# A change to a kernel

A Trainium2 kernel in raw Bass. Each change is traced through the code before it is run; then its result is given, and at the end why.

## The inputs

From the reference program:

~~~python
kernel_name = 'mk_adj_preln_d2_adj_r2_a67b18'
~~~

The reference program's inputs, by name, type and shape:

~~~text
x: float32 [4096, 128]
adj: float32 [4096, 4096]
L0_gnn_embed: float32 [128, 128]
L0_gnn_layer: float32 [256, 128]
L0_gnn_embed_bias: float32 [128]
L0_gnn_layer_bias: float32 [128]
L1_gnn_beta1: float32 [1]
L1_gnn_beta2: float32 [1]
~~~

## The kernel

This version passes the check below. Parts that the changes do not touch are left out, as marked.

~~~python
import numpy as np
import concourse.bass as bass
import concourse.mybir as mybir
from collections import namedtuple
from contextlib import ExitStack
def build(nc, x, adj, adj_t, embed, layer, embed_bias, layer_bias, beta1, beta2, out):
    f32, f16, b16, i32 = mybir.dt.float32, mybir.dt.float16, mybir.dt.bfloat16, mybir.dt.int32
    ACT, ALU, AX = mybir.ActivationFunctionType, mybir.AluOpType, mybir.AxisListType
    ts, ds = bass.ts, bass.ds
    N, F = out.shape
    P = 128
    NB = N // P
    CH = 512
    CB = CH // P
    NC = N // CH
    TB = 4
    NT = NB // TB
# ... lines 18 to 21 left out
    AW = 2 * F + 1
    XP = 4
    EPS, MAX_TANH, LN_EPS, NORM_EPS, LEAK = 1e-7, 1.0 - 1e-6, 1e-5, 1e-12, 0.3
    TINY = 1e-30
    FS = 256.0
# ... lines 27 to 39 left out
    with ctx:
        def sb(name, shape, dt=f32):
            return ctx.enter_context(nc.sbuf_tensor(name, shape, dt))
        def sem(name):
            return ctx.enter_context(nc.semaphore(name))
# ... lines 45 to 47 left out
        x_sb = sb("x_sb", [P, NB, F])
# ... lines 49 to 54 left out
        h1_sb = set1[:, NB * F:2 * NB * F].rearrange("p (b f) -> p b f", f=F)
# ... lines 56 to 59 left out
        src = [src0, set1_h[:, 2 * N:2 * N + NB * AW].rearrange("p (b w) -> p b w", w=AW)]
# ... lines 61 to 77 left out
        t1 = sb("t1", [P, CB, F])
        t2 = sb("t2", [P, CB, F])
        t3 = sb("t3", [P, CB, F])
        rows_x, rows_n = ([t, h_all[:, (1 + MR) * HW + j * CB * F:(1 + MR) * HW + (j + 1) * CB * F]
                           .rearrange("p (b f) -> p b f", f=F)] for j, t in ((0, t1[:, :, :]), (1, t3[:, :, :])))
        at_sb = accs[:, :, :].rearrange("p b w -> p (b w)")[:, 0:CH]
        at_sq = accs[:, :, :].rearrange("p b w -> p (b w)")[:, CH:2 * CH]
# ... lines 85 to 88 left out
        lb = sb("lb", [P, F])
        bsq = sb("bsq", [P, F])
        y2 = sb("y2", [P, 2])
# ... lines 92 to 109 left out
        small = sb("small", [P, 16, NB])
        hh = sb("hh", [P, NB])
# ... lines 112 to 114 left out
        stats = sb("stats", [P, NB, 6])
        mean_var = sb("mean_var", [P, NB, 2])
# ... lines 117 to 119 left out
        acc_ps = ctx.enter_context(nc.psum_tensor("acc_ps", [P, CB, 512], f32))
        g_ps = [s_ps[:, i, 0:CH].rearrange("p (b f) -> p b f", f=F) for i in range(2)]
        h1_ps = [s_ps[:, i // 2, ts(i % 2, CH)].rearrange("p (b f) -> p b f", f=F) for i in range(4)]
        gb_ps = acc_ps[:, 0, 0:NB]
        w_ps = s_ps[:, 0, 0:CH].rearrange("p (b f) -> p b f", f=F)
        xt_ps = s_ps[:, 1, 0:CH]
        ht_ps = [acc_ps[:, 2 + i, :] for i in range(2)]
        n_ps = acc_ps[:, 2, 0:CB]
        w_last_ps = acc_ps[:, 3, :].rearrange("p (b f) -> p b f", f=F)
        xt_before_ps = xt_ps
        columns_ps = s_ps[:, 0, ds((SB - 1) * CH, CH)]
        columns = t2[:, :, :].rearrange("p b f -> p (b f)")
        score_ps = s_ps[:, 0, :]
        turn_ps = s_ps[:, 1, :].rearrange("p (b j) -> p b j", b=CB)
        own_ps = acc_ps[:, 0:2, 0:2 * PW]
        mir_ps = acc_ps[:, 2:4, 0:2 * PW]
        sums_all_ps = acc_ps[:, 0, 2 * PW:3 * PW]
        slot_ps = s_ps[:, 0, 0:CH]
        early_ps = acc_ps[:, 1, 0:AW]
# ... lines 139 to 142 left out
        tile_in = [sem(f"tile_in{k}") for k in range(NT)]
        agg_tiles = sem("agg_tiles")
        vec = sem("vec")
        asked = sem("asked")
        told = sem("told")
# ... lines 148 to 161 left out
        at_ready = sem("at_ready")
        w_done = sem("w_done")
        w_read = sem("w_read")
        xn_ready = [sem(f"xn_ready{i}") for i in range(2)]
        xt_done = [sem(f"xt_done{i}") for i in range(2)]
# ... lines 167 to 172 stand in the diff
        ph_done = [sem(f"ph_done{i}") for i in range(2)]
        pl_done = [sem(f"pl_done{i}") for i in range(2)]
        pl_early = sem("pl_early")
        pv_done = [sem(f"pv_done{i}") for i in range(2)]
        acc_out = [sem(f"acc_out{i}") for i in range(2)]
# ... lines 178 to 218 left out
        class Chain:
            def __init__(self, eng, s):
                self.eng, self.s, self.base, self.n = eng, s, 0, 0
            def __call__(self, ins):
                ins.then_inc(self.s, 1)
                self.n += 1
                self.eng.wait_ge(self.s, self.base + self.n)
        Half = namedtuple("Half", "la a b h n off pair row own_tile mir_tile")
        Row = namedtuple("Row", "la a first last")
# ... lines 228 to 238 left out
                        off = off_count[0] if b > a else None
                        off_count[0] += b > a
                        half.append(Half(la, a, b, h, len(half), off, off // 2 if b > a else None, la * NC + a,
                                         own_tile, own_tile + 1))
        NH = len(half)
# ... lines 244 to 250 stand in the diff
        SUMS_AT_OF = {4: (0, 1), 5: (2,), 6: (3,), 7: (4,), 8: (5,), 14: (6,), SUMS_AT: (7,)}
        def tile_wait(eng, q):
            eng.wait_ge(tile_in[q % AR], 16 * (NC + q // AR + 1))
        def at(n):
# ... lines 255 to 261 stand in the diff
        @block.sync
        def _(sp):
            for i in range(XP):
                sp.dma_start(x_sb[:, ts(i, NB // XP), :], x_v[:, ts(i, NB // XP), :]).then_inc(x_in[i], 16)
            def load(k, c):
                sp.dma_start(ring[:, k, :, :], adj_tiles[k, c, :, :, :]).then_inc(tile_in[k], 16)
            for k in range(NT):
                load(k, 0)
            with sp.Fori(1, NC) as c:
                for k in range(NT):
                    sp.wait_ge(agg_tiles, (c - 1) * NT + (k + 1))
                    load(k, c)
            def pair_tiles():
                for q, (k, c, _, _) in enumerate(tile_of):
                    if q < AR:
                        sp.wait_ge(agg_tiles, (NC - 1) * NT + (q + 1))
# ... lines 278 to 285 left out
            def all_tiles():
                for la in range(2):
                    for k in range(NT):
                        if la == 0:
                            sp.wait_ge(agg_tiles, (NC - 1) * NT + (k + 1))
# ... lines 291 to 293 left out
                    with sp.Fori(1, NC) as c:
                        for k in range(NT):
# ... lines 296 to 303 left out
        def _(pool):
# ... lines 305 to 310 left out
            pool.affine_select(out=ident[:, :], in_=ident[:, :], compare_op=ALU.not_equal, fill=1.0,
                               base=0, pattern=[[-1, P]], channel_multiplier=1).then_inc(consts_made, 1)
            pool.wait_ge(consts_made, 6)
            pool.memset(tiny[ds(QP, QP), :], 0.0).then_inc(consts_made, 1)
            pool.wait_ge(consts_made, 7)
            pool.wait_ge(h1_done, NC)
            pool.memset(src[0][:, :, 2 * F:AW], FS).then_inc(consts_made, 1)
            pool.wait_ge(xn_ready[0], NC)
            pool.wait_ge(agg_tiles, NC * NT)
            pool.memset(src[1][:, :, 2 * F:AW], FS).then_inc(consts_made, 1)
# ... lines 321 to 333 left out
            with pool.Fori(0, NC) as c:
                pool.wait_ge(out_ready, c + 1)
                pool.dma_start(out_v[:, ds(c * CB, CB), :], x_sb[:, ds(c * CB, CB), :]).then_inc(stored, 16)
            pool.wait_ge(stored, 16 * NC)
        @block.tensor
        def _(pe):
# ... lines 340 to 369 left out
            def layer_product(w_ps):
# ... lines 371 to 375 left out
                last.then_inc(w_done, 1)
# ... lines 377 to 380 left out
            def aggregate(c, parity, prev, prev2):
                agg = acc_ps[:, parity, :]
                for k in range(NT):
                    pe.wait_ge(tile_in[k], 16 * c + 16)
                    if prev2 and k == 0:
                        pe.wait_ge(at_ready, c - 1)
# ... lines 387 to 392 left out
                    last.then_inc(agg_tiles, 1)
                    if prev and k == 0:
                        pe.wait_ge(at_ready, c)
                        wait(pe, w_read, c - 1)
                        layer_product(w_ps)
                    if prev2 and k == 3:
                        pe.wait_ge(xn_ready[0], c - 1)
# ... lines 400 to 411 left out
            def last_products():
                pe.wait_ge(at_ready, NC)
                layer_product(w_last_ps)
            def before_last_columns():
                pe.wait_ge(xn_ready[0], NC - 1)
# ... lines 417 to 461 left out
            def chunk(la, c, first):
# ... lines 463 to 474 left out
                elif la == 0:
                    pe.wait_ge(xn_ready[1], c)
# ... lines 477 to 483 left out
            def shifted_attention(la):
                if la == 0:
# ... lines 486 to 488 left out
                    pe.wait_ge(xn_ready[0], NC)
# ... lines 490 to 499 left out
                if la == 0:
# ... lines 501 to 503 left out
                    pe.wait_ge(xn_ready[1], NC)
# ... lines 505 to 531 left out
            def mirrored_sum(x):
                pe.wait_ge(mir_made, x.off + 1)
                wait(pe, flushed, x.pair)
                if x.off == 0:
                    pe.wait_ge(w_read, NC)
# ... lines 537 to 584 left out
            def columns_turned(n):
                la, c = turned_at[n]
                rows = rows_n[c % 2] if la else t3
                pe.wait_ge(xn_ready[la], c + 1)
# ... lines 589 to 613 left out
            pe.wait_ge(w_read, NC - 1)
# ... lines 615 to 623 left out
        def _(act):
# ... lines 625 to 627 left out
            for dst, s in ((w1[:, F:2 * F], layer[0:F, :]), (w2[:, :], layer[F:2 * F, :]),
                           (lb[:, :], layer_bias.rearrange("(a f) -> a f", a=1).to_broadcast([P, F])),
# ... lines 630 to 632 left out
            asks = [0, 0]
            def on(func, dst, s, **kw):
                asks[1] += 1
                act.wait_ge(asked, asks[0] + asks[1])
                nc.scalar.activation(dst, s, func, **kw).then_inc(told, 1)
            def log_terms(z, plus, minus):
                on(ACT.Ln, plus, z, bias=1.0)
                on(ACT.Ln, minus, z, bias=1.0, scale=-1.0)
            def sm(i, w):
                return small[:, i, 0:w]
            def relu(r):
                act.wait_ge(xs_ready, r + 1)
                nc.scalar.activation(h_sb[:, ts(r, CB), :], scr_b[:, ts(r, CB), :], ACT.Relu).then_inc(h_ready, 1)
            def g_out(r):
                act.wait_ge(g_done, r + 1)
                for b in range(CB):
                    q = r * CB + b
                    nc.scalar.activation(h1_sb[:, q, :], g_ps[r % 2][:, b, :], ACT.Square,
                                         accum_out=small[:, 10, q:q + 1])
                nc.scalar.activation(scr_a[:, ts(r, CB), :], g_ps[r % 2], ACT.Copy).then_inc(g_copied, 1)
            def h1_out(r):
# ... lines 654 to 656 left out
                nc.scalar.activation(h1_sb[:, ts(r, CB), :], h1_ps[r % 4], ACT.Copy).then_inc(h1_copied, 1)
            relu(0)
            for r in range(NC):
# ... lines 660 to 662 left out
                nc.scalar.activation(ht_sb[:, ds(r * CH, CH)], ht_ps[r % 2], ACT.Copy).then_inc(ht_copied, 1)
# ... lines 664 to 666 left out
            log_terms(sm(4, NB), sm(5, NB), sm(6, NB))
            on(ACT.Tanh, sm(5, NB), sm(4, NB))
            for r in range(NC // 2):
                h1_out(r)
            log_terms(sm(4, NB), sm(5, NB), sm(6, NB))
            for r in range(NC // 2, NC):
                h1_out(r)
            start = asks[1]
# ... lines 675 to 682 stand in the diff
                else:
# ... lines 684 to 709 stand in the diff
                turn(c2 * 2, 0, False)
                turn(c2 * 2 + 1, 1, False)
            turn(NC - 2, 0, False)
            asks_gnn = start + NC * ASKS_CHUNK
            def exps(la, c, t):
                act.wait_ge(clamped[la], c * NS + (t + 1))
                nc.scalar.activation(e_ring[:, t % ER, :], e_ring[:, t % ER, :], ACT.Exp,
                                     bias=p_log[:, 0:1]).then_inc(exp_done[la], 1)
            def p_hi(la, c, t):
                act.wait_ge(mask_done[la], c * NS + (t + 1))
                wait(act, pv_done[la], c * NS + (t + 1 - LAG))
                nc.scalar.activation(ph_ring[:, t % LAG, :], m_ring[:, t % LAG, :], ACT.Copy)\
                    .then_inc(ph_done[la], 1)
            def sums_leave(la, c):
                act.wait_ge(pv_done[la], c * NS + NS)
                nc.scalar.activation(sums_in, acc_ps[:, :, 0:PW], ACT.Copy).then_inc(acc_out[la], 1)
            def ask_of(la, c, n):
                act.wait_ge(asked, c * ASKS_ROWS[la] + (asks_la[la] + n + 1))
            def averages(la, c):
                ask_of(la, c, 0)
                for b in range(CB):
                    last = nc.scalar.activation(t1[:, b, :], sums_in[:, b, 0:F], ACT.Copy, scale=small[:, 0, b:b + 1])
                last.then_inc(told, 1)
            def squares(c):
                ask_of(0, c, 1)
                for b in range(CB):
                    last = nc.scalar.activation(t2[:, b, :], t1[:, b, :], ACT.Square,
                                                accum_out=small[:, 2, b:b + 1])
                last.then_inc(told, 1)
            def rows_hi(c):
                nc.scalar.activation(src[1][:, ds(c * CB, CB), F:2 * F], t1[:, :, :], ACT.Copy, scale=FS)\
                    .then_inc(told, 1)
            def normalised(c):
                ask_of(0, c, 2)
                for b in range(CB):
                    last = nc.scalar.activation(t3[:, b, :], t1[:, b, :], ACT.Copy, scale=small[:, 1, b:b + 1])
                last.then_inc(xn_ready[1], 1)
            def column_sums_leave(la, part, ps):
                act.wait_ge(sums_done[la], part + 1)
                nc.scalar.activation(col_sums[:, part, :], ps, ACT.Copy).then_inc(sums_out[la], 1)
            def chunk(la, c, first):
                for t in range(NS):
                    if la == 0 and not first and t == NS - 1:
                        split_columns(1, c - 1, slot_ps)
                    exps(la, c, t)
                    if la == 0 and not first and t == NS - 3:
                        normalised(c - 1)
                    if not first and t == LAG - 2:
# ... lines 758 to 760 left out
                    elif not first:
                        p_hi(la, c - 1, NS - 1)
                    if not first and t == LAG:
                        averages(la, c - 1)
                    if la == 0 and not first and t == LAG + 4:
# ... lines 766 to 770 left out
            def shifted_attention(la):
# ... lines 772 to 781 left out
                if la == 0:
                    squares(NC - 1)
# ... lines 784 to 786 left out
                    split_columns(1, NC - 1, slot_ps)
            def raise_scores(x):
                act.wait_ge(scored, x.n + 1)
                wait(act, own_added, x.n + 1 - VR)
                nc.scalar.activation(values[x.n % VR], score_ps, ACT.Exp, bias=beta_bias[:, x.la:x.la + 1],
                                     scale=beta_scale[:, x.la:x.la + 1]).then_inc(raised, 1)
            def high_halves(x):
# ... lines 794 to 798 left out
                nc.scalar.activation(halves(words[x.n % WR])[:, WORD_HI, :], values[x.n % VR], ACT.Copy)\
                    .then_inc(hi_made, 1)
            def first_flush(x):
# ... lines 802 to 804 left out
                nc.scalar.activation(mirror_sums[:, ds(x.b * CB, CB), :].rearrange("p (k b) w -> p k (b w)", k=2),
                                     mir_ps, ACT.Copy).then_inc(flushed, 1)
            def first_total(i):
                act.wait_ge(row_summed, i + 1)
                wait(act, inverse_made, i)
                nc.scalar.activation(sums_in.rearrange("p (k b) w -> p k (b w)", k=2), own_ps, ACT.Copy)\
                    .then_inc(total_made, 1)
            def row_averages(i):
                act.wait_ge(inverse_made, i + 1)
                for b in range(CB):
                    last = nc.scalar.activation(rows_x[i % 2][:, b, :], sums_in[:, b, 0:F], ACT.Copy,
                                                scale=fin[:, i % 2, 0, b:b + 1])
                last.then_inc(averaged, 1)
            def row_squares(i):
                act.wait_ge(leaked, i + 1)
                wait(act, xt_done[1], i - 1)
                for b in range(CB):
                    last = nc.scalar.activation(rows_n[i % 2][:, b, :], rows_x[i % 2][:, b, :], ACT.Square,
                                                accum_out=fin[:, i % 2, 1, b:b + 1])
                last.then_inc(squared, 1)
                nc.scalar.activation(src[1][:, ds(i * CB, CB), F:2 * F], rows_x[i % 2], ACT.Copy, scale=FS)\
                    .then_inc(src_hi, 1)
            def row_normalised(i):
                act.wait_ge(scale_made, i + 1)
                for b in range(CB):
                    last = nc.scalar.activation(rows_n[i % 2][:, b, :], rows_x[i % 2][:, b, :], ACT.Copy,
                                                scale=fin[:, i % 2, 2, b:b + 1])
                last.then_inc(xn_ready[1], 1)
            def columns_leave(n):
                la, c = turned_at[n]
# ... lines 835 to 840 stand in the diff
                act.wait_ge(columns_out, columns_before[n] + 1)
                nc.scalar.activation(xt[la][:, 0, ds(c * CH, CH)], columns, ACT.Copy).then_inc(xt_hi[la], 1)
            def slot(n):
                if n % LAYER == SUMS_AT + 1:
                    la = n // LAYER
# ... lines 846 to 848 left out
                    nc.scalar.activation(sums_all, sums_all_ps, ACT.Copy).then_inc(sums_copied, 1)
                    act.wait_ge(sums_copied, la + 1)
                    nc.scalar.activation(sums_parts, sums_all, ACT.Copy).then_inc(sums_split, 1)
# ... lines 852 to 867 left out
                if i is not None and i < NC:
                    row_squares(i)
                i = row_ending.get(n - 9)
                if i is not None and i < NC:
                    row_normalised(i)
# ... lines 873 to 879 stand in the diff
            act.wait_ge(flags, 1)
            with act.If(act.value_load(beta_big[0:1, 0:1]) == 0):
                pairs()
            with act.Else():
                for la in range(2):
                    shifted_attention(la)
        @block.vector
        def _(dve):
            step = Chain(dve, vec)
            answers, asks = [0, 0], [0]
            V = nc.vector
            def ask(ins, n=1):
                ins.then_inc(asked, n)
                asks[0] += n
                dve.wait_ge(asked, answers[0] + asks[0])
            def answered(n=1):
                answers[1] += n
                dve.wait_ge(told, answers[0] + answers[1])
            def sm(i, w):
                return small[:, i, 0:w]
            def total(dst, s):
                step(V.tensor_reduce(dst, s, axis=AX.X, op=ALU.add))
            def inv_sqrt(y, v, t):
                step(V.tensor_scalar(y.bitcast(i32), v.bitcast(i32), 1, None, ALU.logical_shift_right))
                step(V.tensor_scalar(y.bitcast(i32), y.bitcast(i32), -1.0, float(0x5F3759DF), ALU.mult, ALU.add))
                for _ in range(3):
                    step(V.tensor_tensor(t, y, y, ALU.mult))
                    step(V.scalar_tensor_tensor(t, t, -0.5, v, ALU.mult, ALU.mult))
                    step(V.scalar_tensor_tensor(y, t, 1.5, y, ALU.add, ALU.mult))
            def norm(n, rn, squares, eps, w):
                v, t = sm(14, w), sm(15, w)
                step(V.tensor_scalar(v, squares, TINY, None, ALU.max))
                inv_sqrt(rn, v, t)
# ... lines 913 to 919 stand in the diff
                step(V.tensor_scalar(s, u, 1.0 / 13, None, ALU.mult))
# ... lines 921 to 926 stand in the diff
                step(V.tensor_scalar(u, z, SERIES, None, ALU.is_lt))
# ... lines 928 to 939 stand in the diff
                step(V.tensor_tensor(x2, al, al, ALU.mult))
                V.tensor_scalar(xy, xy, 2.0, 1.0, ALU.mult, ALU.add)
                step(V.tensor_tensor(x2, x2, ww, ALU.mult))
                step(V.scalar_tensor_tensor(den, x2, y, xy, ALU.mult, ALU.add))
                step(V.tensor_scalar(den, den, EPS, None, ALU.max))
                V.scalar_tensor_tensor(xy, xy, y, al, ALU.add, ALU.mult)
                step(V.reciprocal(den, den))
                V.tensor_scalar(x2, x2, -1.0, 1.0, ALU.mult, ALU.add)
                step(V.tensor_tensor(xy, xy, den, ALU.mult))
                step(V.tensor_tensor(x2, x2, den, ALU.mult))
            def blocks(r):
                return range(r * CB, (r + 1) * CB)
            for i in range(XP):
                dve.wait_ge(x_in[i], 16)
                for b in range(i * NB // XP, (i + 1) * NB // XP):
                    ins = V.bn_stats(stats[:, b, :], x_sb[:, b, :])
                step(ins)
                V.memset(sm(0, NB), 0.0)
                for b in range(i * NB // XP, (i + 1) * NB // XP):
                    ins = V.bn_aggr(mean_var[:, b, :], stats[:, b, :])
            step(ins)
            step(V.tensor_scalar(sm(0, NB), mean_var[:, :, 1], LN_EPS, None, ALU.add))
            inv_sqrt(sm(1, NB), sm(0, NB), sm(2, NB))
            for r in range(NC):
                for b in blocks(r):
                    ins = V.tensor_scalar(scr_b[:, b, :], x_sb[:, b, :], mean_var[:, b, 0:1], small[:, 1, b:b + 1],
                                          ALU.subtract, ALU.mult)
# ... lines 967 to 969 left out
            V.scalar_tensor_tensor(bsq[:, :], w1[:, 0:F], 1.0, eb[:, :], ALU.mult, ALU.mult,
                                   accum_out=web[:, :]).then_inc(web_made, 1)
            dve.wait_ge(weights_in, 16 * 5)
            for i, b in enumerate((eb, lb)):
                dve.wait_ge(web_made, i + 1)
                V.scalar_tensor_tensor(bsq[:, :], b[:, :], 1.0, b[:, :], ALU.mult, ALU.mult,
                                       accum_out=y2[:, i:i + 1]).then_inc(web_made, 1)
            for b in range(NB):
                ins = V.scalar_tensor_tensor(v_sb[:, b, :], scr_b[:, b, :], 0.0, scr_b[:, b, :],
                                             ALU.max, ALU.mult, accum_out=hh[:, b:b + 1])
            step(ins)
            norm(sm(0, NB), sm(1, NB), hh[:, :], EPS, NB)
            atanh_over(sm(2, NB), sm(0, NB), sm(1, NB), NB)
            dve.wait_ge(g_copied, NC)
            norm(sm(0, NB), sm(1, NB), sm(10, NB), EPS, NB)
            dve.wait_ge(gb_done, 1)
            product_scalars(sm(0, NB), sm(2, NB), gb_ps, sm(10, NB), y2[:, 0:1], NB)
# ... lines 987 to 989 left out
            step(V.tensor_scalar(sm(7, NB), x2, y2[:, 0:1], None, ALU.mult))
            V.tensor_tensor(rr, rr, sm(10, NB), ALU.mult)
            step(V.scalar_tensor_tensor(cross, cross, 2.0, sm(7, NB), ALU.mult, ALU.add))
            step(V.tensor_tensor(cross, cross, x2, ALU.mult))
            step(V.tensor_tensor(rr, rr, cross, ALU.add))
            norm(sm(0, NB), sm(1, NB), rr, EPS, NB)
            atanh_over(sm(2, NB), sm(0, NB), sm(1, NB), NB)
            V.tensor_tensor(xy, xy, sm(2, NB), ALU.mult)
            step(V.tensor_tensor(x2, x2, sm(2, NB), ALU.mult))
            V.tensor_scalar(scr_b[:, 0, :], eb[:, :], small[:, 13, 0:1], None, ALU.mult).then_inc(bias_part, 1)
            for b in range(NB):
                if b + 1 < NB:
                    V.tensor_scalar(scr_b[:, b + 1, :], eb[:, :], small[:, 13, b + 1:b + 2], None, ALU.mult)\
                        .then_inc(bias_part, 1)
                dve.wait_ge(bias_part, b + 1)
                V.scalar_tensor_tensor(v_sb[:, b, :], scr_a[:, b, :], small[:, 12, b:b + 1],
                                       scr_b[:, b, :], ALU.mult, ALU.add).then_inc(v_ready, 1)
            step(V.tensor_scalar(beta_nsign[:, :], beta[:, :], -1.0, None, ALU.mult))
            step(V.tensor_tensor(beta_abs[:, :], beta[:, :], beta_nsign[:, :], ALU.max))
            step(V.tensor_scalar(beta_scale[:, :], beta[:, :], 1.0 / FS ** 2, None, ALU.mult))
            step(V.tensor_scalar(beta_bias[:, :], beta_abs[:, :], -1.0, P_LOG, ALU.mult, ALU.add))
            step(V.tensor_scalar(beta_sign[:, :], beta[:, :], 0.0, None, ALU.is_ge))
            step(V.tensor_scalar(beta_sign[:, :], beta_sign[:, :], 2.0, -1.0, ALU.mult, ALU.add))
            step(V.tensor_scalar(beta_nsign[:, :], beta_sign[:, :], -1.0, None, ALU.mult))
            step(V.tensor_tensor(beta_top[:, :], beta_abs[:, 0:1], beta_abs[:, 1:2], ALU.max))
            V.tensor_scalar(beta_big[:, :], beta_top[:, :], BETA_MAX, None, ALU.is_gt).then_inc(flags, 1)
            assert asks[0] == answers[1]
            start = answers[1]
            steps_start = step.n
            def split_columns(la, c, ps):
# ... lines 1020 to 1027 stand in the diff
                dve.wait_ge(w_done, c + 1)
                norm(sm(4, CB), sm(1, CB), n_ps, EPS, CB)
# ... lines 1030 to 1043 stand in the diff
                                                 accum_out=small[:, 2, CB + b:CB + b + 1])
                step(ins)
                V.tensor_tensor(sm(7, CB), sm(7, CB), n_ps, ALU.mult)
                for b in range(CB):
                    ins = V.scalar_tensor_tensor(t2[:, b, :], t1[:, b, :], 1.0, lb[:, :], ALU.mult, ALU.mult,
                                                 accum_out=small[:, 9, b:b + 1])
                step(ins)
# ... lines 1051 to 1065 stand in the diff
                for b in range(CB):
# ... lines 1067 to 1078 stand in the diff
                step(ins)
                V.tensor_scalar(small[:, 2, 0:CB], mean_var[:, 0:CB, 1], LN_EPS, None, ALU.add)
# ... lines 1081 to 1101 stand in the diff
                step(V.tensor_tensor(sm(0, CB), sm(0, CB), sm(1, CB), ALU.mult))
                step(V.tensor_scalar(sm(0, CB), sm(0, CB), NORM_EPS, None, ALU.max))
                step(V.reciprocal(sm(1, CB), sm(0, CB)))
                for b in range(CB):
# ... lines 1106 to 1121 stand in the diff
                wait(dve, mask_done[la], c * NS + (t + 1 - ER))
                V.tensor_scalar(e_ring[:, t % ER, :], s_ps[:, t % 2, :], beta_scale[:, la:la + 1], 0.0,
                                ALU.mult, ALU.min).then_inc(clamped[la], 1)
            def mask(la, c, t):
                k, half_tile = t * SB // TB, t * SB % TB
                dve.wait_ge(exp_done[la], c * NS + (t + 1))
# ... lines 1128 to 1133 left out
            def p_lo(la, c, t, n=1):
                dve.wait_ge(ph_done[la], c * NS + (t + 1))
                wait(dve, pv_done[la], c * NS + (t + 1 - LAG))
                V.tensor_tensor(pl_ring[:, t % LAG, :], m_ring[:, t % LAG, :], ph_ring[:, t % LAG, :],
                                ALU.subtract).then_inc(pl_done[la], n)
            def averages(la, c):
                step.base, step.n = c * ROWS[la] + steps_la[la], 0
# ... lines 1141 to 1143 left out
                step(V.tensor_scalar(sm(1, CB), den, TINY, None, ALU.max))
                V.reciprocal(sm(0, CB), sm(1, CB)).then_inc(asked, 1)
            def mean_rows(la, c, part):
                if part == 0:
                    dve.wait_ge(told, c * TOLD_ROWS[la] + (told_la[la] + 1))
                for b in range(part * CB // 2, (part + 1) * CB // 2):
                    ins = V.scalar_tensor_tensor(t1[:, b, :], mean_row[:, :], zero[:, b:b + 1], t1[:, b, :],
                                                 ALU.mult, ALU.add)
# ... lines 1152 to 1154 left out
            def leaky(la, c):
                dve.wait_ge(vec, c * ROWS[la] + (steps_la[la] + step.n))
                ins = V.scalar_tensor_tensor(t1[:, :, :], t1[:, :, :], LEAK, t1[:, :, :], ALU.mult, ALU.max)
                if la == 0:
                    ins.then_inc(asked, 1)
                else:
                    step(ins)
                    rows = ds(c * CB, CB)
                    V.tensor_tensor(x_sb[:, rows, :], x_sb[:, rows, :], t1[:, :, :], ALU.add).then_inc(out_ready, 1)
            def rows_lo(c):
                rows = ds(c * CB, CB)
                dve.wait_ge(told, c * TOLD_ROWS[0] + (told_la[0] + 3))
                V.scalar_tensor_tensor(src[1][:, rows, 0:F], t1[:, :, :], FS, src[1][:, rows, F:2 * F],
                                       ALU.mult, ALU.subtract)
            NORM_PARTS = 13
            def norm_part(la_c, i):
                v, y, w = sm(2, CB), sm(1, CB), sm(3, CB)
                if i == 0:
                    dve.wait_ge(told, la_c * TOLD_ROWS[0] + (told_la[0] + 2))
# ... lines 1174 to 1182 left out
                elif i == NORM_PARTS - 1:
                    V.tensor_scalar(y, y, 1.0 / NORM_EPS, FS, ALU.min, ALU.mult).then_inc(asked, 1)
                    return
                elif i % 3 == 0:
                    ins = V.tensor_tensor(w, y, y, ALU.mult)
                elif i % 3 == 1:
                    ins = V.scalar_tensor_tensor(w, w, -0.5, v, ALU.mult, ALU.mult)
                else:
                    ins = V.scalar_tensor_tensor(y, w, 1.5, y, ALU.add, ALU.mult)
# ... lines 1192 to 1197 left out
            def chunk(la, c, first):
                for t in range(NS):
                    between = la == 0 and not first
# ... lines 1201 to 1240 left out
            def row_maxima(la):
                dve.wait_ge(xt_lo[la], NC)
                with dve.Fori(0, NB) as b:
                    dve.wait_ge(rows_in[la], b * 16 + 16)
                    for j in range(NC):
# ... lines 1246 to 1249 left out
                        V.scalar_tensor_tensor(t2[:, :, :].rearrange("p b f -> p (b f)"), s_ps[:, 0, 0:CH],
                                               beta_sign[:, la:la + 1], t1[:, :, :].rearrange("p b f -> p (b f)"),
                                               ALU.mult, ALU.add).then_inc(max_step[la], 1)
# ... lines 1253 to 1256 left out
                    V.tensor_reduce(ext[:, ds(b, 1)], ext8[:, :], axis=AX.X, op=ALU.max).then_inc(rows_used[la], 1)
# ... lines 1258 to 1302 left out
            def flush(x):
# ... lines 1304 to 1306 left out
                V.tensor_tensor(kept, kept, mir_ps, ALU.add).then_inc(flushed, 1)
            def row_total(i):
                r = rows_of[i]
                both = sums_in.rearrange("p (k b) w -> p k (b w)", k=2)
                if r.a:
                    dve.wait_ge(row_summed, i + 1)
                    dve.wait_ge(flushed, half[r.first].la * NP + r.a * NC - r.a * (r.a + 1) // 2)
                    V.tensor_tensor(both, own_ps, mirror_sums[:, ds(r.a * CB, CB), :]
                                    .rearrange("p (k b) w -> p k (b w)", k=2), ALU.add).then_inc(total_made, 1)
                dve.wait_ge(total_made, i + 1)
                V.reciprocal(fin[:, i % 2, 0, :], sums_in[:, :, F]).then_inc(inverse_made, 1)
            def row_leaky(i):
# ... lines 1319 to 1321 left out
                if r.la == 1:
                    dve.wait_ge(leaked, i + 1)
                    q = ds(r.a * CB, CB)
                    V.tensor_tensor(x_sb[:, q, :], x_sb[:, q, :], t, ALU.add).then_inc(out_ready, 1)
            def row_scale(i, part):
# ... lines 1327 to 1342 left out
                else:
                    newton()
                    newton()
                    V.tensor_scalar(y, y, 1.0 / NORM_EPS, FS, ALU.min, ALU.mult).then_inc(scale_made, 1)
            row_steps = [0]
            def low_rows(i):
                q = ds(i * CB, CB)
                dve.wait_ge(src_hi, i + 1)
                V.scalar_tensor_tensor(src[1][:, q, 0:F], rows_x[i % 2], FS, src[1][:, q, F:2 * F],
                                       ALU.mult, ALU.subtract)
            def columns_low(n):
                la, c = turned_at[n]
                dve.wait_ge(xt_hi[la], c + 1)
                V.tensor_tensor(xt[la][:, 1, ds(c * CH, CH)], columns, xt[la][:, 0, ds(c * CH, CH)], ALU.subtract)\
                    .then_inc(xt_lo[la], 1)
            def sums_in_parts(la):
                dve.wait_ge(sums_split, 4 * la + 1)
                tail, last = ds(2 * QP, 2 * QP), ds(3 * QP, QP)
                V.tensor_tensor(sums_left[tail], sums_all[tail], sums_parts[tail, :], ALU.subtract)\
# ... lines 1362 to 1365 left out
                V.tensor_tensor(sums_parts[last, :], sums_left[last], sums_parts[last, :], ALU.subtract)\
# ... lines 1367 to 1391 left out
                    row_scale(i, 0)
                i = row_ending.get(n - 8)
                if i is not None and i < NC:
                    row_scale(i, 1)
                    low_rows(i)
# ... lines 1397 to 1403 stand in the diff
            with dve.If(dve.value_load(beta_big[0:1, 0:1]) == 0):
                pairs()
            with dve.Else():
                for la in range(2):
                    shifted_attention(la)
# ... lines 1409 to 1423 left out
~~~

## The check

Each version is built for the chip and then run in the instruction-level simulator with its race detector on. The run must end, and the outputs must be finite and agree with the reference within bounds. A version can fail by a data race, a semaphore race, a deadlock, NaN or inf, wrong values, a read of memory that it has not written, or a refusal by the build. The simulator fills memory that was never written with NaN and refuses most reads of bytes that still belong to an earlier tile.

## Change 1, to the kernel above

~~~diff
--- before.py
+++ after.py
@@ -167,6 +167,8 @@
         xt_hi = [sem(f"xt_hi{i}") for i in range(2)]
         xt_lo = [sem(f"xt_lo{i}") for i in range(2)]
         columns_out = sem("columns_out")
+        chunk_rows = sem("chunk_rows")
+        chunk_low = sem("chunk_low")
         s_done = [sem(f"s_done{i}") for i in range(2)]
         exp_done = [sem(f"exp_done{i}") for i in range(2)]
         mask_done = [sem(f"mask_done{i}") for i in range(2)]
@@ -244,7 +246,7 @@
         LAYER = NH // 2
         NP = NC * (NC - 1) // 2
         row_ending = {r.last: i for i, r in enumerate(rows_of)}
-        LAST_CHUNK_AT = 12
+        LAST_CHUNK_AT = 11
         turned_at = {LAST_CHUNK_AT: (0, NC - 1), **{rows_of[a].last + 10: (1, a) for a in range(NC)}}
         columns_before = {n: sum(m < n for m in turned_at) for n in turned_at}
         SUMS_AT = 2 * NC - 1
@@ -255,7 +257,7 @@
             return half[n] if 0 <= n < NH else None
         def c_last(c):
             return isinstance(c, int) and c == NC - 1
-        PAUSES = 12
+        PAUSES = 11
         ASKS_CHUNK = 5
         ASKS_ROWS = (3, 1)
         block = ctx.enter_context(nc.Block())
@@ -675,8 +677,7 @@
             def split_columns(la, c, ps):
                 act.wait_ge(xt_done[la], c + 1)
                 nc.scalar.activation(xt[la][:, 0, ds(c * CH, CH)], ps, ACT.Copy).then_inc(xt_hi[la], 1)
-            def gnn_chunk(c, parity, first, pause=None):
-                pause = pause or (lambda i: None)
+            def gnn_chunk(c, parity, first):
                 act.wait_ge(agg_tiles, c * NT + NT)
                 if first:
                     act.wait_ge(h1_copied, NC)
@@ -684,26 +685,67 @@
                     act.wait_ge(w_done, c)
                 nc.scalar.activation(at_sq, acc_ps[:, parity, :], ACT.Square)
                 nc.scalar.activation(at_sb, acc_ps[:, parity, :], ACT.Copy).then_inc(at_ready, 1)
-                pause(-1)
                 on(ACT.Tanh, sm(5, CB), sm(4, CB))
                 if c_last(c):
                     split_columns(0, c - 1, xt_before_ps)
-                for i in range(4):
-                    pause(i)
                 log_terms(sm(4, CB), sm(5, CB), sm(6, CB))
-                pause(4)
                 if not first and not c_last(c):
                     split_columns(0, c - 1, xt_ps)
                 on(ACT.Tanh, sm(5, CB), sm(4, CB))
-                for i in (5, 6):
+                on(ACT.Copy, x_sb[:, ds(c * CB, CB), :], t1[:, :, :])
+            def turn(c, parity, first):
+                asks[0], asks[1] = c * ASKS_CHUNK + start, 0
+                gnn_chunk(c, parity, first)
+                assert asks[1] == ASKS_CHUNK
+            def last_chunk(pause):
+                c = NC - 1
+                asks[0], asks[1] = c * ASKS_CHUNK + start, 0
+                rows = ds(c * CB, CB)
+                def asked_for():
+                    asks[1] += 1
+                    act.wait_ge(asked, asks[0] + asks[1])
+                act.wait_ge(agg_tiles, c * NT + NT)
+                act.wait_ge(w_done, c)
+                nc.scalar.activation(at_sq, acc_ps[:, 1, :], ACT.Square)
+                nc.scalar.activation(at_sb, acc_ps[:, 1, :], ACT.Copy).then_inc(at_ready, 1)
+                pause(-1)
+                on(ACT.Tanh, sm(5, CB), sm(4, CB))
+                split_columns(0, c - 1, xt_before_ps)
+                pause(0)
+                pause(1)
+                asked_for()
+                for b in range(CB):
+                    last = nc.scalar.activation(t3[:, b, :], t1[:, b, :], ACT.Square,
+                                                accum_out=small[:, 2, CB + b:CB + b + 1])
+                last.then_inc(told, 1)
+                for i in (2, 3, 4):
                     pause(i)
-                on(ACT.Copy, x_sb[:, ds(c * CB, CB), :], t1[:, :, :])
-                for i in range(7, PAUSES):
+                log_terms(sm(4, CB), sm(5, CB), sm(6, CB))
+                pause(5)
+                on(ACT.Tanh, sm(5, CB), sm(4, CB))
+                for i in (6, 7, 8):
                     pause(i)
-            def turn(c, parity, first, pause=None):
-                asks[0], asks[1] = c * ASKS_CHUNK + start, 0
-                gnn_chunk(c, parity, first, pause)
-                assert asks[1] == ASKS_CHUNK
+                on(ACT.Copy, x_sb[:, rows, :], t1[:, :, :])
+                asked_for()
+                for b in range(CB):
+                    nc.scalar.activation(t2[:, b, :], t1[:, b, :], ACT.Relu,
+                                         bias=small[:, 3, b:b + 1]).then_inc(chunk_rows, 1)
+                for b in range(CB):
+                    act.wait_ge(chunk_rows, b + 1)
+                    last = nc.scalar.activation(t3[:, b, :], t2[:, b, :], ACT.Square,
+                                                accum_out=small[:, 2, CB + b:CB + b + 1])
+                last.then_inc(told, 1)
+                pause(9)
+                asked_for()
+                for b in range(CB):
+                    last = nc.scalar.activation(t2[:, b, :], t2[:, b, :], ACT.Copy, scale=small[:, 1, b:b + 1])
+                last.then_inc(chunk_rows, 1)
+                act.wait_ge(chunk_rows, CB + 1)
+                nc.scalar.activation(src[0][:, rows, F:2 * F], t2[:, :, :], ACT.Copy, scale=FS).then_inc(told, 1)
+                for b in range(CB):
+                    last = nc.scalar.activation(t3[:, b, :], t2[:, b, :], ACT.Copy, scale=small[:, 9, b:b + 1])
+                last.then_inc(xn_ready[0], 1)
+                pause(10)
             turn(0, 0, True)
             turn(1, 1, False)
             with act.Fori(1, NC // 2 - 1) as c2:
@@ -835,6 +877,8 @@
                 act.wait_ge(xt_done[la], c + 1)
                 if la:
                     wait(act, xt_lo[1], c)
+                else:
+                    act.wait_ge(chunk_low, 1)
                 nc.scalar.activation(columns, columns_ps, ACT.Copy).then_inc(columns_out, 1)
             def columns_high(n):
                 la, c = turned_at[n]
@@ -873,7 +917,7 @@
             def between(i):
                 slot(i + 1)
             def pairs():
-                turn(NC - 1, 1, False, between)
+                last_chunk(between)
                 for n in range(PAUSES + 1, NH + 4):
                     slot(n)
             asks_la = [asks_gnn, asks_gnn + NC * ASKS_ROWS[0]]
@@ -913,7 +957,7 @@
                 V.tensor_tensor(n, rn, v, ALU.mult)
                 step(V.tensor_scalar(rn, rn, 1.0 / eps, None, ALU.min))
                 step(V.tensor_scalar(n, n, eps, None, ALU.max))
-            def atanh_over(c, n, rn, w):
+            def atanh_over(c, n, rn, w, meanwhile=None):
                 z, lp, lm, u, s = (sm(i, w) for i in (4, 5, 6, 7, 8))
                 ask(V.tensor_scalar(z, n, MAX_TANH, None, ALU.min), 2)
                 step(V.tensor_tensor(u, z, z, ALU.mult))
@@ -921,6 +965,8 @@
                 for k in (11, 9, 7, 5, 3):
                     step(V.scalar_tensor_tensor(s, s, 1.0 / k, u, ALU.add, ALU.mult))
                 step(V.scalar_tensor_tensor(s, s, 1.0, z, ALU.add, ALU.mult))
+                if meanwhile:
+                    meanwhile()
                 answered(2)
                 step(V.tensor_tensor(lp, lp, lm, ALU.subtract))
                 step(V.scalar_tensor_tensor(s, lp, -0.5, s, ALU.mult, ALU.add))
@@ -928,12 +974,14 @@
                 step(V.tensor_tensor(s, s, u, ALU.mult))
                 step(V.scalar_tensor_tensor(s, lp, 0.5, s, ALU.mult, ALU.add))
                 step(V.tensor_tensor(c, s, rn, ALU.mult))
-            def product_scalars(nw, c, gb, ww, y, w):
+            def product_scalars(nw, c, gb, ww, y, w, meanwhile=None):
                 z, th, den, al, xy, x2 = (sm(i, w) for i in (4, 5, 6, 11, 12, 13))
                 step(V.tensor_tensor(z, nw, c, ALU.mult))
                 ask(V.tensor_scalar(z, z, EPS, None, ALU.max))
                 step(V.reciprocal(al, z))
                 step(V.tensor_tensor(al, al, c, ALU.mult))
+                if meanwhile:
+                    meanwhile()
                 answered()
                 step(V.tensor_tensor(al, al, th, ALU.mult))
                 V.tensor_tensor(xy, al, gb, ALU.mult)
@@ -1020,8 +1068,7 @@
                 dve.wait_ge(xt_hi[la], c + 1)
                 V.tensor_tensor(xt[la][:, 1, ds(c * CH, CH)], ps, xt[la][:, 0, ds(c * CH, CH)], ALU.subtract)\
                     .then_inc(xt_lo[la], 1)
-            def gnn_chunk(c, first, pause=None):
-                pause = pause or (lambda i: None)
+            def gnn_chunk(c, first):
                 w_in = w_last_ps if c_last(c) else w_ps
                 rows = ds(c * CB, CB)
                 both, squares = slice(CB, 2 * CB), small[:, 2, 0:2 * CB]
@@ -1030,14 +1077,12 @@
                 ask(V.tensor_copy(sm(4, CB), sm(4, CB)))
                 if c_last(c):
                     split_columns(0, c - 1, xt_before_ps)
-                pause(0)
                 answered()
                 step(V.tensor_tensor(sm(3, CB), sm(5, CB), sm(1, CB), ALU.mult))
                 for b in range(CB):
                     ins = V.scalar_tensor_tensor(t1[:, b, :], w_in[:, b, :], small[:, 3, b:b + 1],
                                                  h1_sb[:, c * CB + b, :], ALU.mult, ALU.add)
                 step(ins)
-                pause(1)
                 V.tensor_tensor(sm(7, CB), sm(3, CB), sm(3, CB), ALU.mult)
                 for b in range(CB):
                     ins = V.scalar_tensor_tensor(t2[:, b, :], t1[:, b, :], 1.0, t1[:, b, :], ALU.mult, ALU.mult,
@@ -1051,15 +1096,11 @@
                 V.tensor_copy(sm(10, CB), small[:, 2, both]).then_inc(w_read, 1)
                 dve.wait_ge(w_read, c + 1)
                 step(V.tensor_tensor(small[:, 2, 0:CB], sm(7, CB), hh[:, rows], ALU.add))
-                pause(2)
                 norm(sm(0, 2 * CB), sm(1, 2 * CB), squares, EPS, 2 * CB)
-                pause(3)
                 atanh_over(sm(2, CB), sm(0, CB), sm(1, CB), CB)
-                pause(4)
                 if not first and not c_last(c):
                     split_columns(0, c - 1, xt_ps)
                 product_scalars(small[:, 0, both], sm(2, CB), sm(9, CB), sm(10, CB), y2[:, 1:2], CB)
-                pause(5)
                 for b in range(CB):
                     ins = V.tensor_scalar(t2[:, b, :], lb[:, :], small[:, 13, b:b + 1], None, ALU.mult)
                 step(ins)
@@ -1067,12 +1108,10 @@
                     ins = V.scalar_tensor_tensor(t1[:, b, :], t1[:, b, :], small[:, 12, b:b + 1], t2[:, b, :],
                                                  ALU.mult, ALU.add)
                 step(ins)
-                pause(6)
                 ask(V.tensor_tensor(t1[:, :, :], x_sb[:, rows, :], t1[:, :, :], ALU.add))
                 for b in range(CB):
                     ins = V.bn_stats(stats[:, b, :], t1[:, b, :])
                 step(ins)
-                pause(7)
                 V.memset(sm(0, CB), 0.0)
                 for b in range(CB):
                     ins = V.bn_aggr(mean_var[:, b, :], stats[:, b, :])
@@ -1081,21 +1120,17 @@
                 for b in range(CB):
                     ins = V.tensor_scalar(t2[:, b, :], t1[:, b, :], mean_var[:, b, 0:1], None, ALU.subtract)
                 step(ins)
-                pause(8)
                 for b in range(CB):
                     ins = V.scalar_tensor_tensor(t3[:, b, :], t2[:, b, :], 0.0, t2[:, b, :], ALU.max, ALU.mult,
                                                  accum_out=small[:, 2, CB + b:CB + b + 1])
                 step(ins)
-                pause(9)
                 step(V.tensor_scalar(squares, squares, TINY, None, ALU.max))
                 inv_sqrt(sm(1, 2 * CB), squares, sm(3, 2 * CB))
-                pause(10)
                 for b in range(CB):
                     ins = V.tensor_scalar(t2[:, b, :], t2[:, b, :], 0.0, small[:, 1, b:b + 1], ALU.max, ALU.mult)
                 step(ins)
                 V.tensor_tensor(sm(0, CB), small[:, 1, both], small[:, 2, both], ALU.mult)
                 step(V.tensor_scalar(src[0][:, rows, F:2 * F], t2[:, :, :], FS, None, ALU.mult))
-                pause(11)
                 answered()
                 step(V.scalar_tensor_tensor(src[0][:, rows, 0:F], t2[:, :, :], FS, src[0][:, rows, F:2 * F],
                                             ALU.mult, ALU.subtract))
@@ -1106,16 +1141,83 @@
                     ins = V.tensor_scalar(t3[:, b, :], t2[:, b, :], small[:, 1, b:b + 1], FS, ALU.mult, ALU.mult)
                 ins.then_inc(xn_ready[0], 1)
             STEPS = 82
-            def gnn_turn(c, first, pause=None):
+            def gnn_turn(c, first):
                 step.base, step.n = c * STEPS + steps_start, 0
                 answers[0], answers[1], asks[0] = c * ASKS_CHUNK + start, 0, 0
-                gnn_chunk(c, first, pause)
+                gnn_chunk(c, first)
                 assert step.n == STEPS and answers[1] == ASKS_CHUNK, (step.n, answers[1])
             gnn_turn(0, True)
             with dve.Fori(1, NC - 1) as c:
                 gnn_turn(c, False)
             steps_gnn = steps_start + NC * STEPS
             asks_gnn = start + NC * ASKS_CHUNK
+            def last_chunk(pause):
+                c = NC - 1
+                step.base, step.n = c * STEPS + steps_start, 0
+                answers[0], answers[1], asks[0] = c * ASKS_CHUNK + start, 0, 0
+                rows = ds(c * CB, CB)
+                both, squares = slice(CB, 2 * CB), small[:, 2, 0:2 * CB]
+                dve.wait_ge(w_done, c + 1)
+                norm(sm(4, CB), sm(1, CB), n_ps, EPS, CB)
+                ask(V.tensor_copy(sm(4, CB), sm(4, CB)))
+                split_columns(0, c - 1, xt_before_ps)
+                pause(0)
+                answered()
+                step(V.tensor_tensor(sm(3, CB), sm(5, CB), sm(1, CB), ALU.mult))
+                for b in range(CB):
+                    ins = V.scalar_tensor_tensor(t1[:, b, :], w_last_ps[:, b, :], small[:, 3, b:b + 1],
+                                                 h1_sb[:, c * CB + b, :], ALU.mult, ALU.add)
+                ask(ins)
+                V.tensor_tensor(sm(7, CB), sm(3, CB), sm(3, CB), ALU.mult)
+                pause(1)
+                for b in range(CB):
+                    ins = V.scalar_tensor_tensor(t2[:, b, :], t1[:, b, :], 1.0, lb[:, :], ALU.mult, ALU.mult,
+                                                 accum_out=small[:, 9, b:b + 1])
+                step(ins)
+                V.tensor_tensor(sm(7, CB), sm(7, CB), n_ps, ALU.mult).then_inc(w_read, 1)
+                dve.wait_ge(w_read, c + 1)
+                V.tensor_tensor(small[:, 2, 0:CB], sm(7, CB), hh[:, rows], ALU.add)
+                pause(2)
+                answered()
+                step(V.tensor_copy(sm(10, CB), small[:, 2, both]))
+                norm(sm(0, 2 * CB), sm(1, 2 * CB), squares, EPS, 2 * CB)
+                pause(3)
+                atanh_over(sm(2, CB), sm(0, CB), sm(1, CB), CB, lambda: pause(4))
+                product_scalars(small[:, 0, both], sm(2, CB), sm(9, CB), sm(10, CB), y2[:, 1:2], CB,
+                                lambda: pause(5))
+                pause(6)
+                for b in range(CB):
+                    ins = V.tensor_scalar(t2[:, b, :], lb[:, :], small[:, 13, b:b + 1], None, ALU.mult)
+                step(ins)
+                for b in range(CB):
+                    ins = V.scalar_tensor_tensor(t1[:, b, :], t1[:, b, :], small[:, 12, b:b + 1], t2[:, b, :],
+                                                 ALU.mult, ALU.add)
+                step(ins)
+                pause(7)
+                ask(V.tensor_tensor(t1[:, :, :], x_sb[:, rows, :], t1[:, :, :], ALU.add))
+                for b in range(CB):
+                    ins = V.bn_stats(stats[:, b, :], t1[:, b, :])
+                step(ins)
+                V.memset(sm(0, CB), 0.0)
+                for b in range(CB):
+                    ins = V.bn_aggr(mean_var[:, b, :], stats[:, b, :])
+                step(ins)
+                V.tensor_scalar(small[:, 2, 0:CB], mean_var[:, 0:CB, 1], LN_EPS, None, ALU.add)
+                ask(V.tensor_scalar(sm(3, CB), mean_var[:, 0:CB, 0], -1.0, None, ALU.mult))
+                pause(8)
+                answered(2)
+                step(V.tensor_scalar(squares, squares, TINY, None, ALU.max))
+                inv_sqrt(sm(1, 2 * CB), squares, sm(3, 2 * CB))
+                step(V.tensor_tensor(sm(0, CB), small[:, 1, both], small[:, 2, both], ALU.mult))
+                step(V.tensor_tensor(sm(0, CB), sm(0, CB), sm(1, CB), ALU.mult))
+                step(V.tensor_scalar(sm(0, CB), sm(0, CB), NORM_EPS, None, ALU.max))
+                step(V.reciprocal(sm(9, CB), sm(0, CB)))
+                ask(V.tensor_scalar(sm(9, CB), sm(9, CB), FS, None, ALU.mult))
+                pause(9)
+                answered()
+                V.scalar_tensor_tensor(src[0][:, rows, 0:F], t2[:, :, :], FS, src[0][:, rows, F:2 * F],
+                                       ALU.mult, ALU.subtract).then_inc(chunk_low, 1)
+                pause(10)
             tile_base = [16 * NC * (1 + la) for la in range(2)]
             def clamp(la, c, t):
                 dve.wait_ge(s_done[la], c * NS + (t + 1))
@@ -1397,7 +1499,7 @@
             def between(i):
                 slot(i + 1)
             def pairs():
-                gnn_turn(NC - 1, False, between)
+                last_chunk(between)
                 for n in range(PAUSES + 1, NH + 5):
                     slot(n)
             dve.wait_ge(flags, 1)
~~~

### Trace

1. Diff in order.
 - New semaphores `chunk_rows`, `chunk_low`. `LAST_CHUNK_AT` and `PAUSES` go from 12 to 11.
 - ScalarE: `gnn_chunk`/`turn` lose `pause`. New `last_chunk` covers chunk NC-1 (at_sq, at_sb, t1, t2, t3, small rows 1, 2, 3, 9, src[0], x_sb; `asked`, `told`, `xn_ready[0]`).
 - `columns_leave` for layer 0 waits `chunk_low`. `pairs` calls `last_chunk`.
 - VectorE: `atanh_over` and `product_scalars` gain `meanwhile`; `gnn_chunk` loses its pauses. New `last_chunk` (n_ps in bank 2, w_last_ps in bank 3, t1, t2, small, src[0]; `w_read`, `chunk_low`).

2. Do `asked` and `told` balance? VectorE asks: tanh 1, t1 rows 2, logs 3-4, tanh 5, t1 sum 6, `-mean` in sm(3) 7, sm(9) 8. ScalarE waits in the same order: `on` 1, `asked_for` 2, `log_terms` 3 and 4, `on` 5, Copy 6, `asked_for` 7, `asked_for` 8. `told` comes from tanh 1, squares 2, logs 3-4, tanh 5, Copy 6, squares 7, src high 8. VectorE takes 1, 1, 2, 1, 2, 1 = 8. Both sides use base `c*ASKS_CHUNK + start`, so the sequences agree one for one.

3. Do the step counts matter? The old chunk: norm 14, sm(3) 1, t1 1, two t2 steps, small row 2 1, norm 14, atanh 14, product 11, then 24 more, giving 82. The new chunk: 14+1+1+1+14+14+11+2+2+1+11+4 = 76, with no assertion. `step` counts from its own base `c*STEPS + steps_start`, which chunk NC-2 leaves exact. A later reader would need 82 only through `steps_la`, and those lines belong to `shifted_attention`, the other branch. The printed row work uses its own semaphores (`inverse_made`, `leaked`, `scale_made`). The body of `newton` is left out; nothing printed ties it to `steps_gnn`.

4. Pauses: does every slot run once? ScalarE: -1, 0, 1, 2-4, 5, 6-8, 9, 10 give slots 0 to 11. VectorE: 0 to 10 give slots 1 to 11. Both continue at `PAUSES + 1` = 12. No slot is skipped or doubled.

5. Can the interleaving deadlock? ScalarE finishes slots 1-2 before ask 2, while VectorE issues ask 2 before slot 2. Slots 3-5 sit before asks 3-4; VectorE issues those before slot 5. ScalarE slot 6 is before ask 5, VectorE slot 6 after it but before its answer. ScalarE slots 7-9 precede ask 6; VectorE slots 7 and 8 precede ask 6, and slot 9 comes after ask 7 and before `answered(2)`. ScalarE slot 10 is before ask 8, VectorE slot 10 after ask 8 and before its answer. At each pause the same-numbered slot on the other engine is reachable without the pending answer.

6. PE at slot 11 waits `xn_ready[0]` = NC, which ScalarE raises after slot 10 and before slot 11. Layer 1 has that shape already: `row_normalised` runs at `row_ending.get(n - 9)`, the turn at `last + 10`, one slot later. The slot bodies are partly left out, but this placement matches a printed one, and the cyclic wait is not found.

7. t3: the square scratch overwrites it. PE's transpose of chunk NC-2 reads t3; `split_columns(0, c - 1, ...)` on ScalarE waits `xt_done[0] >= c` first. VectorE writes no t3 in the new function. The final t3 follows the scratch through told 7, VectorE's `answered(2)` and ask 8, which ScalarE awaits. Closed.

8. t1: `ask(ins)` on its last write orders the ScalarE squares. VectorE's next t1 write follows `answered()` for told 2. ScalarE's Copy and Relu read the sum after asks 6 and 7. Could `row_averages(0)` overwrite t1 too early? It needs row 0 complete, and row 0 includes column chunk NC-1, whose xt comes from the turn after this t3 is made. That orders it.

9. t2: VectorE's last uses (lb products) finish before ask 6, so the Relu write is free. Each square waits `chunk_rows >= b + 1`. The four scale operations then raise it to 5 = CB + 1, awaited before the src high copy. VectorE reads t2 after told 8, and `chunk_low` follows. `columns` is t2: `columns_leave` waits both `xt_done[0]` and `chunk_low`, closing the write-after-read.

10. small: `-mean` in sm(3) is read by Relu; `inv_sqrt` reuses sm(3, 8) only after told 7, behind the Relus in FIFO order. Squares land in `small[:, 2, CB:]` by ScalarE, and VectorE copies them to sm(10) after told 2, or clamps them after told 7. The unwaited write of `small[:, 2, 0:CB]` precedes a stepped instruction, so `norm` starts after it. sm(9) was consumed by `product_scalars` before it receives the scale.

11. PSUM: `w_read` now rides on the sm(7) multiply by n_ps. The t1 reads of bank 3 precede it on VectorE, and no later line reads n_ps or w_last_ps. PE's `mirrored_sum` waits `w_read` = NC, so it does not collide in banks 2-3.

12. `xn_ready[0]` NC no longer implies the src[0] low half. Who reads it? PE sums over chunk NC-1 need scores from its xt; `xt_lo[0]` NC comes from VectorE's `columns_low`, issued after the low write, and `columns_leave` waits `chunk_low` anyway. The column sum of part 7 sits at slot SUMS_AT, after the turn at 11; its lines are left out. Pool's memset of src[1], overlapping h1_sb, waits `xn_ready[0]` NC; h1 was read before ask 2, so the chain holds.

13. Two engines now raise `xn_ready[0]`. ScalarE's increment comes after PE's turn of chunk NC-2 through `xt_done[0]`, so the wait for NC-1 cannot be met by it.

14. Arithmetic: Relu(t1 - mean) scaled by small row 1 equals the old t2. sm(9) = FS / norm equals the old factor. The Trainium skill says ACTIVATE computes func(scale * in + bias) with per-partition operands, so the new forms are legal.

15. Forecast: no fault follows from the printed lines. The riskiest access is t2 being overwritten by `columns_leave` while VectorE still forms the low half; `act.wait_ge(chunk_low, 1)` closes it. The residual risk lies in the omitted slot bodies.

Verdict before the run: it passes the check (chance of passing: 82 in 100).

### Result

The version passed the check. It also gave the right result on a Trainium2 chip.

## Why change 1 passed

A near version failed with a data race:

~~~text
RaceCondition: Single-core race (core 0)
WRITE(t2) without proper synchronization with prior op READ(t2) which is DVE instruction #1390, but this WRITE is only synchronized with DVE instructions through #1389.
Prior Instruction I-16228 : DVE TensorScalarPtr wait:S[told]>=48 out=[dt.float16@src0_set+7196:[[8224, 128], [257, 4], [1, 128]]] in=[dt.float32@t2_set:[[512, 128], [1, 512]], 256, dt.float16@src0_set+7324:[[8224, 128], [257, 4], [1, 128]]] op0=AluOpType.mult reverse0=False op1=AluOpType.subtract reverse1=False apply_transpose=False is_tensor_scalar_addr=False is_scalar_tensor_tensor=True is_tensor_tensor_scan=False negate_second_output=False 
[cut]
~~~

From that version to this one:

~~~diff
--- before.py
+++ after.py
@@ -169,4 +169,5 @@
         columns_out = sem("columns_out")
         chunk_rows = sem("chunk_rows")
+        chunk_low = sem("chunk_low")
         s_done = [sem(f"s_done{i}") for i in range(2)]
         exp_done = [sem(f"exp_done{i}") for i in range(2)]
@@ -877,4 +878,6 @@
                 if la:
                     wait(act, xt_lo[1], c)
+                else:
+                    act.wait_ge(chunk_low, 1)
                 nc.scalar.activation(columns, columns_ps, ACT.Copy).then_inc(columns_out, 1)
             def columns_high(n):
@@ -1214,5 +1217,5 @@
                 answered()
                 V.scalar_tensor_tensor(src[0][:, rows, 0:F], t2[:, :, :], FS, src[0][:, rows, F:2 * F],
-                                       ALU.mult, ALU.subtract)
+                                       ALU.mult, ALU.subtract).then_inc(chunk_low, 1)
                 pause(10)
             tile_base = [16 * NC * (1 + la) for la in range(2)]
~~~

The place most likely to break is `t2`, because `columns` is a view of it. In the new `last_chunk`, VectorE forms the low half of `src[0]` from `t2` after its last `answered()`. ScalarE meanwhile goes on: it raises `xn_ready[0]`, the PE turns the rows into `columns_ps`, and `columns_leave` copies that over `columns`. Before the change VectorE raised `xn_ready[0]` itself, after a `step` on its low-half write, so `xt_done[0]` implied that the read of `t2` was over. Now ScalarE raises it, so `xt_done[0]` says nothing of that read.

`.then_inc(chunk_low, 1)` on the low-half write and `act.wait_ge(chunk_low, 1)` in `columns_leave` restore the order.

The near version lacks only these. Its message names a WRITE of `t2` synchronized with DVE through #1389 against the READ by #1390. That instruction waits `S[told]>=48` and writes fp16 into `src0_set` from `t2` with mult and subtract, which is this low-half operation. The count fits: 5 earlier asks, 7 chunks of 5, and 8 asks here make 48. The writer is not named; it is likely the copy in `columns_leave`. The rule, that a write must be ordered after an earlier read, comes from the message.

The trace in hindsight. Step 9 decided it: `columns` is `t2`, and `columns_leave` waits both `xt_done[0]` and `chunk_low`. The near run confirms that `chunk_low` is the wait that matters. Recounted: 8 asks against 8 answers, 82 old steps, 76 new ones, `chunk_rows` 5.

Step 3 (the use of `steps_la`), step 6 (slot order at slot 11), the `row_averages` part of step 8 and the column-sum part of step 12 rested partly on left-out slot or branch lines. The pass settles them for the path that the check ran. The run on the chip gave the right result too. Only `pairs` calls `last_chunk`, and the near version's message names an instruction of `last_chunk`, so that run took the `pairs` branch of `beta_big`; nothing printed shows a run of the other.

To carry over. When a ready signal such as `xn_ready[0]` moves to another engine, check which reads by the old engine it used to prove finished, and that each buffer reused behind it whose reads no other chain covers, here `t2` as `columns`, has its own wait.
